# A change to a kernel

A Trainium2 kernel in raw Bass. Each change is traced through the code before it is run; then its result is given, and at the end why.

## The inputs

From the reference program:

~~~python
kernel_name = 'mk_adaln_ffn_d2_seqx_r4_50f7b5'
~~~

The reference program's inputs, by name, type and shape:

~~~text
x: float32 [64, 64, 1024]
cond_512: float32 [64, 128]
L0_cond_weights: float32 [4, 64, 64, 3]
L0_cond_biases: float32 [4, 64]
L0_cond_mod_w: float32 [4, 64, 128]
L0_cond_mod_b: float32 [4, 64]
L0_ffn_identity: float32 [1024, 1024]
L1_cond_weights: float32 [4, 64, 64, 3]
L1_cond_biases: float32 [4, 64]
L1_cond_mod_w: float32 [4, 64, 128]
L1_cond_mod_b: float32 [4, 64]
L1_ffn_W_base: float32 [1024, 1024]
L1_ffn_b_base: float32 [1024]
L1_ffn_lora_A: float32 [16, 8, 1024]
L1_ffn_lora_B: float32 [16, 1024, 8]
L1_ffn_router_W: float32 [16, 1024]
L1_ffn_router_b: float32 [16]
L1_ffn_domain_prior: float32 [16]
L1_ffn_active: int32 [4]
~~~

## The kernel

This version passes the check below. Parts that the changes do not touch are left out, as marked.

~~~python
from contextlib import ExitStack
import concourse.bass as bass
import numpy as np
from concourse import mybir
ALU = mybir.AluOpType
ACT = mybir.ActivationFunctionType
F32 = mybir.dt.float32
F32R = mybir.dt.float32r
I32 = mybir.dt.int32
AX_X = mybir.AxisListType.X
NB, C, L = 64, 64, 1024
P = 128
# ... lines 13 to 15 left out
NL, K = 4, 3
# ... lines 17 to 21 left out
CHUNKS = L // P
SCALE = 1.0 / float(np.sqrt(C * K ** 2))
EPS = 1e-8
BLUR = (0.25, 0.75)
E_TOT, E_ACT, R = 16, 4, 8
ZR = E_ACT * R
NZ = ZR + E_ACT
# ... lines 29 to 33 left out
SCALES = ("s_all", "lam1", "lam1_pairs", "lam2", "lam3", "lam4", "neg4", "beta")
PREP, PREPS = 2, 20
def half(p):
    return slice(C * p, C * p + C)
def ffn_outs(ly, pairs):
    return len(BLOCKS[ly["lora"]]) * (pairs + 1)
def block_outs(ly, pairs, e):
    return len(BLOCKS[ly["lora"]]) * pairs + e + 1
def block_cols(ly, e):
# ... lines 43 to 48 stand in the diff
    with ExitStack() as ctx:
        def sb(name, shape, dt=F32):
            return ctx.enter_context(nc.sbuf_tensor(name, shape, dt))
        def sem(name):
            return ctx.enter_context(nc.semaphore(name))
        bank = [ctx.enter_context(nc.psum_tensor(f"bank{i}", [P, 512], F32)) for i in range(8)]
# ... lines 55 to 60 left out
        ident = sb("ident", [P, P])
# ... lines 62 to 66 left out
        wt = sb("wt", [P, NL, K, C])
        blur_n = sb("blur_n", [P, 6, C])
        blur_t = sb("blur_t", [P, 6, C])
# ... lines 70 to 73 left out
        m1, m2, m3, m4 = mst[:, 0:3], mst[:, 3:7], mst[:, 7:10], mst[:, 10:14]
# ... lines 75 to 82 left out
            return bass.AP(one.tensor, one.offset, [list(one.ap[0]), [one.ap[1][0] + by, 2]] + [list(d) for d in one.ap[2:]])
        x8, y8 = (w[:, 0:2 * NB * (MH + 2)].rearrange("p (e b m) -> p e b m", e=2, b=NB) for w in win)
# ... lines 85 to 97 stand in the diff
        xraw = sb("xraw", [P, 2, L + 2])
        xres = sb("xres", [P, L])
# ... lines 100 to 140 left out
        b_t = f_in[1]
        gate = sb("gate", [P, 16])
# ... lines 143 to 148 stand in the diff
            dict(x=x1, out=a["out"], w=a["L1_cond_weights"], b=a["L1_cond_biases"],
                 mw=a["L1_cond_mod_w"], mb=a["L1_cond_mod_b"], f=a["L1_ffn_W_base"], lora=True),
        ]
        names = ("w_load mw_load params f_load0 f_load1 f_load2 f_load3 modt_acc modt s_acc s_ready w2_acc w2_ready d_acc dvar_ready dsqrt "
                 "wt_acc wt_ready ends_in ends_acc "
                 "edge_ready bias_acc bias_ready fw_acc fw_hi fw_ready chain "
                 "x_load res_load d_made x_hi x_ready w2_hi w2_low v_acc v_hi v_ready u_acc z_own z_hi z_dve z_ready t_acc g_made t_hi "
# ... lines 156 to 168 stand in the diff
            def load_params(ly):
                s = ly["s"]
                for g in range(2):
                    sp.dma_start(w_in[half(g)], ly["w"].rearrange("l o i k -> o l i k")).then_inc(s["w_load"], 16)
# ... lines 173 to 247 left out
        def _(pool):
# ... lines 249 to 263 left out
            for ly in layers:
                s = ly["s"]
                def neighbours(j, ly=ly):
                    s = ly["s"]
                    pool.wait_ge(s["x_load"], 32 * j + 32)
                    for h in range(2):
                        m0, m1 = (xraw[:, h, at:at + L].rearrange("p (n e q) -> p e n q", e=2, q=2)[:, :, :, 0] for at in (0, 2))
                        nc.gpsimd.tensor_tensor(d_f[h][:, :, :], m0, m1, ALU.subtract).then_inc(s["d_made"], 1)
# ... lines 272 to 284 left out
                def edges(j):
                    put_edge(j, 0)
                    put_edge(j, 1)
                def x_next(j):
                    pool.wait_ge(s["t_ready"], 2 * j + 2)
                    pool.wait_ge(s["t_side"], 2 * j + 2)
                    neighbours(j + 1)
                    split_low(j + 1)
                def body(j, last=False):
# ... lines 294 to 300 left out
                for i, (full, hi, lo) in enumerate(((w3_st, w3_h, w3_l), (dn_st, dn_h, dn_l), (w1_st, w1_h, w1_l))):
                    pool.wait_ge(s["split_hi"], i + 1)
                    nc.gpsimd.tensor_tensor(lo[:, :], full.rearrange("p a c -> p (a c)"), hi[:, :].bitcast(F32),
                                            ALU.subtract).then_inc(s["split_ready"], 1)
# ... lines 305 to 315 stand in the diff
        @block.scalar
        def _(act):
            def prep_wt(ly, g):
                act.wait_ge(ly["s"]["wt_acc"], g + 1)
                nc.scalar.copy(wt[:, 2 * g:2 * g + 2, :, :], bank[7][:, 0:2 * K * C].rearrange("p (l k o) -> p l k o", l=2, k=K)
                               ).then_inc(ly["s"]["wt_ready"], 1)
            def prep_sqrt(ly):
                act.wait_ge(ly["s"]["dvar_ready"], 1)
                nc.scalar.activation(dsq, dvar[:, :, :], ACT.Sqrt).then_inc(ly["s"]["dsqrt"], 1)
            def prep_m13(ly):
                act.wait_ge(zs["sta_zero"], 2)
                act.wait_ge(ly["s"]["wt_ready"], 2)
# ... lines 328 to 334 stand in the diff
                    act.wait_ge(layers[0]["s"]["split_ready"], 3)
                for p in range(2):
# ... lines 337 to 348 stand in the diff
                last.then_inc(ly["s"]["mst_ready"], 1)
            def prep_prior():
                act.wait_ge(zs["ln_in"], 1)
                nc.scalar.activation(lnp[:, :], gate[0:E_TOT, 0:1], ACT.Ln).then_inc(zs["ln_ready"], 1)
# ... lines 353 to 358 left out
            def prep(i):
# ... lines 360 to 363 left out
                elif i == 4:
# ... lines 365 to 380 stand in the diff
            def w2_high(ly, j):
                for h in range(2):
                    nc.scalar.activation(w2_h[:, :, h, :], w2_st[:, :, :], ACT.Copy,
                                         scale=ly["lam2"][:, bass.ds(2 * j + h, 1)]).then_inc(ly["s"]["w2_hi"], 1)
            for n, ly in enumerate(layers):
                s = ly["s"]
                s_all, lam1, lam1_pairs, lam2, lam3, lam4, neg4, beta = (ly[k] for k in SCALES)
                if n == 0:
# ... lines 389 to 411 stand in the diff
                    nc.scalar.copy(o_h[h][:, 1:QL + 1], xraw[:, h, 2:L:4])
                    nc.scalar.copy(d_h[h][:, :, 1:QL + 1], d_f[h][:, :, :]).then_inc(s["x_hi"], 1)
                def x_next(j, h, last):
                    act.wait_ge(s["conv_acc"], 2 * j + h + 1)
                    if not last:
                        x_high(ly, j + 1, h)
                    elif not ly["lora"]:
                        x_high(layers[1], 0, h)
                def v_high(j):
                    act.wait_ge(s["v_acc"], j + 1)
                    for h in range(2):
                        nc.scalar.activation(v_h[:, :, h, :], v_ps[:, :, h, :], ACT.Copy,
                                             scale=lam3[:, bass.ds(2 * j + h, 1)]).then_inc(s["v_hi"], 1)
                def z_high(j):
                    act.wait_ge(s["u_acc"], j + 1)
                    for i in range(2):
                        nc.scalar.activation(z_f[half(i), 0, 0:4 - i, :], u_ps[half(0), i::2, :], ACT.Copy,
                                             scale=lam1_pairs[half(0), bass.ds(j, 1)]).then_inc(s["z_own"], 1)
                    act.wait_ge(s["z_own"], 2 * j + 2)
                    nc.scalar.copy(z_h[:, 0, :, :], z_f[:, 0, :, :]).then_inc(s["z_hi"], 1)
# ... lines 432 to 446 left out
                def sum_scaled(j, h):
                    act.wait_ge(s["p_acc"], 2 * j + h + 1)
                    nc.scalar.activation(conv[h][:, 2:HL - 2:2], comp_ps[h][:, 1:QL - 1], ACT.Identity,
                                         scale=lam4[:, bass.ds(2 * j + h, 1)],
                                         bias=beta[:, bass.ds(2 * j + h, 1)]).then_inc(s["p_scaled"], 1)
                def turned_high(j, first=False):
# ... lines 453 to 462 left out
                def gate_exp(j):
                    act.wait_ge(zs["logit_ready"], j + 1)
                    nc.scalar.activation(gate[:, 8:12], gate[:, 4:8], ACT.Exp).then_inc(zs["exp_ready"], 1)
                def zt_out(j):
                    act.wait_ge(zs["zt_acc"], j + 1)
                    nc.scalar.copy(zt[0:98, :], lora_ps[0:98, 256:256 + P]).then_inc(zs["zt_ready"], 1)
                if n == 0:
# ... lines 470 to 507 stand in the diff
                    if ly["lora"]:
# ... lines 509 to 516 left out
                    x_next(j, 1, last)
# ... lines 518 to 524 stand in the diff
                    act.wait_ge(zs["bb_ready"], 1)
# ... lines 526 to 537 left out
        def _(dve):
            v = nc.vector
            stt = v.scalar_tensor_tensor
# ... lines 541 to 559 left out
            def prep_turned(ly, link):
# ... lines 561 to 564 left out
                v.tensor_copy(wsum_t[:, :, :], bank[7][0:C, :].rearrange("p (l o) -> p l o", l=NL)).then_inc(s["modt"], 1)
            def prep_styles(ly, link):
                s, s_all = ly["s"], ly["s_all"]
                dve.wait_ge(s["s_acc"], 1)
# ... lines 569 to 575 stand in the diff
                v.tensor_scalar(dvar[:, :, :], bank[6][:, 0:NL * NB].rearrange("p (l b) -> p l b", l=NL),
# ... lines 577 to 582 stand in the diff
                link(v.tensor_scalar(dtmp[:, :, :], dtmp[:, :, :], -0.5, 1.5, ALU.mult, ALU.add))
                link(v.tensor_tensor(d_all[:, :, :], dtmp[:, :, :], dsq, ALU.mult))
# ... lines 585 to 598 stand in the diff
                link(v.tensor_scalar(add3[:, :], s_all[:, 3, :], bias[:, 2:3], None, ALU.mult))
            def prep_blur_t(ly, link):
                dve.wait_ge(ly["s"]["wt_ready"], 2)
# ... lines 602 to 605 left out
                link(stt(out=blur_t[:, 1:4, :], in0=w3, scalar=BLUR[1], in1=blur_t[:, 1:4, :], op0=ALU.mult, op1=ALU.add))
# ... lines 607 to 612 stand in the diff
                link(last)
                link(stt(out=blur_n[:, 1:4, :], in0=w1n, scalar=BLUR[1], in1=blur_n[:, 1:4, :], op0=ALU.mult, op1=ALU.add))
                stt(out=blur_n[:, 2:5, :], in0=w1n, scalar=BLUR[1], in1=blur_n[:, 2:5, :], op0=ALU.mult, op1=ALU.add
                    ).then_inc(ly["s"]["blur_ready"], 1)
            def prep_w3(ly, link):
                dve.wait_ge(ly["s"]["wt_ready"], 2)
                dve.wait_ge(zs["sta_zero"], 1)
                if ly["lora"]:
                    dve.wait_ge(layers[0]["s"]["split_ready"], 3)
                for p in range(2):
# ... lines 623 to 629 stand in the diff
                    link(stt(out=down[:, at:at + 6, :], in0=blur_t[:, :, :], scalar=tap, in1=down[:, at:at + 6, :],
                             op0=ALU.mult, op1=ALU.add))
                for p in range(2):
                    last = v.tensor_copy(dn_st[half(p), p:5, :], down[half(p), p::2, :])
                link(last)
            def prep_w2(ly):
                v.tensor_copy(w2_st[half(0), 0, :], wt[half(0), 1, 2, :])
                v.tensor_copy(w2_st[half(0), 1, :], wt[half(0), 1, 0, :])
                v.tensor_copy(w2_st[half(1), 0, :], wt[half(1), 1, 1, :]).then_inc(ly["s"]["base_ready"], 1)
            def prep_split(ly, parts):
                for full, hi in ((w3_st, w3_h), (dn_st, dn_h), (w1_st, w1_h))[parts]:
                    if hi is w1_h:
                        dve.wait_ge(ly["s"]["w1_placed"], 1)
                    v.tensor_copy(hi[:, :], full.rearrange("p a c -> p (a c)")).then_inc(ly["s"]["split_hi"], 1)
# ... lines 644 to 649 stand in the diff
                v.tensor_tensor(dst[:, :], bc[2][:, :], add, ALU.add).then_inc(s["bias_ready"], 1)
# ... lines 651 to 684 left out
                v.tensor_copy(const4[:, :], bank[6][:, 256:256 + E_ACT]).then_inc(zs["ar_ready"], 1)
# ... lines 686 to 694 left out
                v.tensor_tensor(b_part[96:97, :], bias_in, bb[96:97, :].bitcast(F32), ALU.subtract).then_inc(zs["bb_ready"], 1)
            def low(dst, ps, lam, high):
                return stt(out=dst, in0=ps, scalar=lam, in1=high.bitcast(F32), op0=ALU.mult, op1=ALU.subtract)
            def w2_low(ly, j):
                for h in range(2):
                    dve.wait_ge(ly["s"]["w2_hi"], 2 * j + h + 1)
                    low(w2_l[:, :, h, :], w2_st[:, :, :], ly["lam2"][:, bass.ds(2 * j + h, 1)], w2_h[:, :, h, :]
                        ).then_inc(ly["s"]["w2_low"], 1)
            def prep(i):
# ... lines 704 to 718 left out
                elif i == 6:
                    prep_roots(ly, link)
# ... lines 721 to 729 stand in the diff
                elif i == 11:
# ... lines 731 to 765 left out
            for n, ly in enumerate(layers):
                s = ly["s"]
                s_all, lam1, lam1_pairs, lam2, lam3, lam4, neg4, beta = (ly[k] for k in SCALES)
                link = linker(n)
                dve.sem_inc(s["ffn_out"], len(BLOCKS[ly["lora"]]))
                if n == 0:
# ... lines 772 to 776 left out
                    v.memset(z_f[half(1), :, 3, :], 0.0)
# ... lines 778 to 792 stand in the diff
                                        ALU.subtract).then_inc(s["fw_ready"], 1)
                def scaled(dst, ps, lam, add, shape, tmp):
                    link(v.tensor_tensor(tmp, ps, lam.broadcast_to(shape), ALU.mult))
                    return v.tensor_tensor(dst, tmp, add.broadcast_to(shape), ALU.add)
                tm = mtmp[:, :]
                def ends_0():
# ... lines 799 to 813 left out
                def ends_1():
                    dve.wait_ge(s["ends_acc"], 1)
                    both = lambda t: t[:, :].unsqueeze(1).unsqueeze(3)
                    scaled(y8[:, :, :, 1:1 + MH], bank[4][:, :].rearrange("p (e b m) -> p e b m", e=2, m=MH), both(lam1), both(add1),
                           [P, 2, NB, MH], tm.rearrange("p (e b m) -> p e b m", e=2, m=MH)).then_inc(s["ends_in"], 1)
                    link(v.memset(z16[:, :, :, 0::2 * MH + 1], 0.0))
                def ends_2():
# ... lines 821 to 829 left out
                    link(v.memset(u16[:, :, :, 0::2 * MH + 1], 0.0))
# ... lines 831 to 837 stand in the diff
                            link(last)
                    last.then_inc(s["ends_in"], 1)
                def ends_4():
# ... lines 841 to 846 left out
                def v_low(j):
                    dve.wait_ge(s["v_hi"], 2 * j + 2)
                    for h in range(2):
                        low(v_l[:, :, h, :], v_ps[:, :, h, :], lam3[:, bass.ds(2 * j + h, 1)], v_h[:, :, h, :]
                            ).then_inc(s["v_ready"], 1)
                def z_low(j):
# ... lines 853 to 878 left out
                        v.tensor_copy(tw[h][half(1), :, :, 1, :], tw[h][half(0), :, :, 0, :].bitcast(F32)).then_inc(s["t_ready"], 1)
# ... lines 880 to 891 left out
                def turned_low(j, part):
                    ks = (slice(0, 6), slice(6, 8))[part]
                    for h in range(2):
                        dve.wait_ge(s["ct_hi"], 4 * j + 2 * part + h + 1)
                        v.tensor_tensor(ct_l[:, ks, h, :], conv_ps[h][:, :].rearrange("p (k o) -> p k o", o=C)[:, ks, :],
                                        ct_h[:, ks, h, :].bitcast(F32), ALU.subtract).then_inc(s["ct_ready"], 1)
                GSTEPS = 7
                def gates(j):
# ... lines 900 to 905 left out
                    v.tensor_scalar(gate[:, 4:8], gate[:, 0:4], gate[:, 12:13], None, ALU.subtract).then_inc(zs["logit_ready"], 1)
# ... lines 907 to 913 left out
                    v.tensor_copy(zcat[:, 2 * ZR:3 * ZR].bitcast(F32R), za[:, :])
# ... lines 915 to 939 stand in the diff
                    w2_low(ly, 1)
# ... lines 941 to 944 left out
                    conv_out(0, 0)
# ... lines 946 to 968 stand in the diff
                    if ly["lora"]:
# ... lines 970 to 978 left out
                    turned_low(j, 0)
# ... lines 980 to 986 stand in the diff
                    with dve.Fori(PREP + PREPS, NPAIR - 1) as j:
# ... lines 988 to 997 left out
        def _(pe):
            mm = nc.tensor.matmul
# ... lines 1000 to 1003 left out
            flat = lambda t: t.rearrange("p q c -> p (q c)")
# ... lines 1005 to 1029 left out
            def prep_first_turns(ly):
# ... lines 1031 to 1033 left out
                pe.wait_ge(s["w2_ready"], 2)
                prep_wt(ly, 0)
            def prep_demod(ly):
                s = ly["s"]
                pe.wait_ge(s["wt_ready"], 1)
# ... lines 1039 to 1052 stand in the diff
                              stop=(k == steps[0][-1]))
                last.then_inc(s["bias_acc"], 1)
# ... lines 1055 to 1139 left out
            def ffn_ranks(j):
                ly = layers[1]
                pe.wait_ge(zs["zt_ready"], j + 1)
                for e, (lo, hi) in enumerate(BLOCKS[True]):
                    _, skip = block_cols(ly, e)
                    mm(ffn_ps[e][:, skip:skip + hi - lo], zt[0:98, :], bb[0:98, lo:hi], start=False, stop=True,
                       skip_group_check=True).then_inc(ly["s"]["ffn_acc"], 1)
            for n, ly in enumerate(layers):
# ... lines 1148 to 1155 left out
                    prep_demod(ly)
                def turn_weights(g0, g1):
# ... lines 1158 to 1165 stand in the diff
                                pe.wait_ge(zs["bb_ready"], 1)
                            else:
                                pe.wait_ge(s["dvar_ready"], 1)
                                pe.wait_ge(s["wt_ready"], 2)
                        for k in range(4):
                            ck = 4 * (g % 2) + k
# ... lines 1172 to 1180 stand in the diff
                        last = mm(bank[4][:, :], flat(m1[:, sh, :, :]), x8[:, :, :, sh:sh + MH].rearrange("p e b m -> p (e b) m"),
                                  start=(sh == 0), stop=(sh == 2))
# ... lines 1183 to 1203 stand in the diff
                            last = mm(out4[:, :, e, :], flat(m4[:, i, :, :]), u16[:, e, :, MH * e + i:MH * e + i + 3:2],
                                      start=(e == 0 and i == 0), stop=(i == 3), skip_group_check=True)
                    last.then_inc(s["ends_acc"], 1)
                def stage_v(j):
                    pe.wait_ge(s["w2_low"], 2 * j + 2)
                    for g in range(2):
                        last = three(comp_ps[0][:, 2 * C * g:2 * C * g + 4 * C], w3_h[:, 2 * C * g:2 * C * g + P],
                                     w3_l[:, 2 * C * g:2 * C * g + P], flat4(w2_h), flat4(w2_l), g == 0, g == 1)
                    last.then_inc(s["v_acc"], 1)
                def stage_u(j):
                    pe.wait_ge(s["v_ready"], 2 * j + 2)
                    for g in range(3):
                        last = three(comp_ps[1][:, C * g:C * (g + 5)], flat(v_h[:, g, :, :]), flat(v_l[:, g, :, :]),
                                     dn_h[:, :], dn_l[:, :], g == 0, g == 2)
                    last.then_inc(s["u_acc"], 1)
                def stage_t(j):
# ... lines 1220 to 1228 left out
                def stage_conv(j, h, first=False):
                    pe.wait_ge(s["t_ready"], 2 * j + h + 1)
                    pe.wait_ge(s["t_side"], 2 * j + h + 1)
                    pe.wait_ge(s["x_ready"], 2 * j + h + 1)
                    for i, slot in enumerate((G0, G1, 4)):
                        last = conv_tap(h, comp_ps[h][:, 0:QL], slot, o_h[h][:, i:i + QL], o_l[h][:, i:i + QL], i == 0, i == 2)
# ... lines 1235 to 1240 stand in the diff
                        last = conv_tap(h, conv_ps[h][:, QL:2 * QL], slot, d_h[h][:, 1, i:i + QL], d_l[h][:, 1, i:i + QL], False, i == 1)
                    last.then_inc(s["conv_acc"], 1)
                def stage_turn(j):
                    for h in range(2):
                        pe.wait_ge(s["c_mid"], 2 * j + h + 1)
# ... lines 1246 to 1249 left out
                def turn_z(j):
                    if ly["lora"]:
                        pe.wait_ge(zs["zcat_ready"], j + 1)
                        nc.tensor.transpose(lora_ps[:, 256:256 + P], zcat[:, :], ident[:, :]).then_inc(zs["zt_acc"], 1)
# ... lines 1254 to 1307 stand in the diff
                        stage_v(j)
# ... lines 1309 to 1324 left out
                def body_lora(j, composed=False):
# ... lines 1326 to 1338 left out
                    stage_turn(j)
# ... lines 1340 to 1346 stand in the diff
                        body(j)
# ... lines 1348 to 1372 left out
~~~

## The check

Each version is built for the chip and then run in the instruction-level simulator with its race detector on. The run must end, and the outputs must be finite and agree with the reference within bounds. A version can fail by a data race, a semaphore race, a deadlock, NaN or inf, wrong values, a read of memory that it has not written, or a refusal by the build. The simulator fills memory that was never written with NaN and refuses most reads of bytes that still belong to an earlier tile.

## Change 1, to the kernel above

~~~diff
--- before.py
+++ after.py
@@ -43,6 +43,10 @@
     lo, hi = BLOCKS[ly["lora"]][e]
     first = ly["lora"] and not e
     return slice(lo + (0 if first else NZ), hi + NZ), (NZ if first else 0)
+def own(ly, g):
+    return not ly["lora"] and g % 2 == 0
+def low_count(ly, g):
+    return g + 1 if ly["lora"] else (g + 1) // 2
 def stores(pairs):
     return 16 * pairs + 16
 def build(nc, a):
@@ -85,13 +89,11 @@
         z16, u16 = (w[:, :].rearrange("p (e b m) -> p e b m", e=2, b=NB) for w in win)
         mtmp = sb("mtmp", [P, 512])
         wsum_t = mtmp[0:C, :].rearrange("i (l o) -> i l o", l=NL)
-        ssq = blur_n[:, 0:NL, :]
-        bc = [blur_n[:, i, :] for i in range(3)]
-        dtmp = ssq
         dvar = wsum
         dsq, d_all = (mtmp[:, i * NL * NB:(i + 1) * NL * NB].rearrange("p (l b) -> p l b", l=NL) for i in range(2))
         style_in = mtmp[0:NB, 0:STYLE]
         edge = sb("edge", [P, NB, 2, 2])
+        scratches = (edge[:, :, :, :].rearrange("p b g m -> p (b g m)").rearrange("p (l c) -> p l c", l=NL), blur_n[:, 0:NL, :])
         f_in = [sb(f"f_in{i}", [P, L]) for i in range(2)]
         fw_h = sb("fw_h", [P, CHUNKS, ROW], F32R)
         fw_l = sb("fw_l", [P, CHUNKS, ROW], F32R)
@@ -143,6 +145,7 @@
         za = sb("za", [P, ZR])
         zcat = sb("zcat", [P, P])
         zt = sb("zt", [P, P], F32R)
+        neg_id = zt
         layers = [
             dict(x=a["x"], out=x1, w=a["L0_cond_weights"], b=a["L0_cond_biases"],
                  mw=a["L0_cond_mod_w"], mb=a["L0_cond_mod_b"], f=a["L0_ffn_identity"], lora=False),
@@ -156,13 +159,14 @@
                  "t_ready blur_ready base_ready w1_placed mst_ready split_hi split_ready t_lo t_side p_acc p_scaled conv_acc c_mid c_edge ct_acc ct_hi ct_ready ffn_acc ffn_out stored").split()
         for n, ly in enumerate(layers):
             ly["s"] = {k: sem(f"{k}_{n}") for k in names}
-            ly["bias_ps"] = bank[5 + n]
+            ly["bias_ps"] = (bank[2], bank[6])[n]
+            ly["scratch"] = scratches[n]
             ly["s_all"] = sb(f"s_all{n}", [P, NL, NB])
             for k, width in (("lam1", NB), ("lam1_pairs", NPAIR), ("lam2", NB + 2), ("lam3", NB), ("lam4", NB), ("neg4", NB), ("beta", NB)):
                 ly[k] = sb(f"{k}_{n}", [P, width])
         zs = {k: sem(k) for k in (
             "style_load style_acc pack_ready lora_in ident_made bias_row_moved ln_in ln_ready sel_ready bt_acc bt_ready ar_acc "
-            "lora_late ar_ready bb_acc bb_ready z_acc logit_ready exp_ready zcat_ready zt_acc zt_ready gate_step sta_zero").split()}
+            "fw_rest fw_own lora_late ar_ready bb_acc bb_ready z_acc logit_ready exp_ready zcat_ready zt_acc zt_ready gate_step sta_zero").split()}
         block = ctx.enter_context(nc.Block())
         @block.sync
         def _(sp):
@@ -305,11 +309,18 @@
                 if not ly["lora"]:
                     neighbours(0)
                     split_low(0)
-                x_next(0)
-                pool.wait_ge(s["edge_ready"], 1)
-                if ly is not layers[0]:
+                if ly["lora"]:
+                    x_next(0)
+                    pool.wait_ge(s["edge_ready"], 1)
                     pool.wait_ge(layers[0]["s"]["ct_acc"], 2 * NPAIR)
-                edges(0)
+                    edges(0)
+                else:
+                    pool.wait_ge(s["t_ready"], 2)
+                    pool.wait_ge(s["t_side"], 2)
+                    neighbours(1)
+                    pool.wait_ge(s["edge_ready"], 1)
+                    edges(0)
+                    split_low(1)
                 with pool.Fori(1, NPAIR - 1) as j:
                     body(j)
                 body(NPAIR - 1, True)
@@ -328,7 +339,8 @@
                 m13 = mst[:, :, :, :].rearrange("p (g i) q c -> p g i q c", g=2)[:, :, 0:3]
                 for p in range(2):
                     nc.scalar.copy(m13[half(p), :, 1, p, :], wt[half(p), 0::2, 1, :])
-                    nc.scalar.copy(m13[half(p), :, 1 - p:3 - p, 1 - p, :], wt[half(p), 0::2, 0::2, :])
+                    last = nc.scalar.copy(m13[half(p), :, 1 - p:3 - p, 1 - p, :], wt[half(p), 0::2, 0::2, :])
+                last.then_inc(ly["s"]["mst_ready"], 1)
             def prep_w1(ly):
                 act.wait_ge(ly["s"]["w2_ready"], 2)
                 if ly["lora"]:
@@ -337,12 +349,15 @@
                     last = nc.scalar.copy(w1_st[half(p), p:p + 3, :], wk[half(p), 0, :, 0, :])
                 last.then_inc(ly["s"]["w1_placed"], 1)
             def prep_m4(ly, ps):
-                act.wait_ge(ly["s"]["blur_ready"], 1)
+                act.wait_ge(ly["s"]["blur_ready"], 2)
                 for p in ps:
                     for q in range(2):
-                        nc.scalar.copy(m4[half(p), q:q + 3, q, :], blur_t[half(p), p::2, :])
+                        last = nc.scalar.copy(m4[half(p), q:q + 3, q, :], blur_t[half(p), p::2, :])
+                if 1 in ps:
+                    last.then_inc(ly["s"]["mst_ready"], 1)
             def prep_m2(ly):
-                act.wait_ge(ly["s"]["blur_ready"], 2)
+                act.wait_ge(zs["sta_zero"], 2)
+                act.wait_ge(ly["s"]["blur_ready"], 1)
                 for p in range(2):
                     last = nc.scalar.copy(m2[half(p), p:p + 3, :, :].rearrange("p i z c -> p (i z c)"),
                                           blur_n[half(p), :, :].rearrange("p n c -> p (n c)"))
@@ -365,16 +380,16 @@
                     prep_wt(ly, 1)
                 elif i == 5:
                     prep_sqrt(ly)
-                elif i == 6:
-                    prep_m13(ly)
                 elif i == 7:
                     prep_w1(ly)
                 elif i == 9:
+                    prep_m2(ly)
+                elif i == 10:
+                    prep_m13(ly)
+                elif i == 11:
                     prep_m4(ly, (0,))
-                elif i == 10:
+                elif i == 12:
                     prep_m4(ly, (1,))
-                elif i == 11:
-                    prep_m2(ly)
                 elif i == PREPS:
                     act.wait_ge(ly["s"]["base_ready"], 2)
                     w2_high(ly, 0)
@@ -389,23 +404,34 @@
                     nc.scalar.dma_start(style_in, a["cond_512"]).then_inc(zs["style_load"], 16)
                     for g in range(2):
                         nc.scalar.dma_start(mw_in[half(g)], ly["mw"].rearrange("l c s -> c l s")).then_inc(s["mw_load"], 16)
+                    act.wait_ge(zs["ident_made"], 2)
+                    nc.scalar.activation(gate[0:1, 15:16], ident[0:1, 0:1], ACT.Sqrt)
                     act.wait_ge(zs["style_acc"], 1)
                     nc.scalar.copy(style_t[:, :], bank[5][:, 0:NB]).then_inc(s["modt"], 1)
+                    nc.scalar.activation(neg_id[:, :], ident[:, :], ACT.Copy, scale=-1.0)
                     act.wait_ge(s["modt_acc"], 1)
                     nc.scalar.copy(mw_t, bank[6][:, :].rearrange("p (l c) -> p l c", l=NL)).then_inc(s["modt"], 1)
                     act.wait_ge(s["w2_acc"], 1)
                     nc.scalar.copy(wsum_t[:, :, :], bank[7][0:C, :].rearrange("p (l o) -> p l o", l=NL)).then_inc(s["modt"], 1)
+                    prep_m2(ly)
                     prep_wt(ly, 0)
                     prep_wt(ly, 1)
+                    prep_m13(ly)
                     prep_sqrt(ly)
-                    prep_m13(ly)
                     prep_w1(ly)
-                    prep_m4(ly, (0, 1))
                 def fw_high(g0, g1):
                     for g in range(g0, g1):
                         act.wait_ge(s["fw_acc"], g + 1)
                         dst = fw_h[:, 4 * (g % 2):4 * (g % 2) + 4, NZ + (g // 2) * P:NZ + (g // 2 + 1) * P]
                         nc.scalar.copy(dst, bank[6 + g % 2][:, :].rearrange("p (k e) -> p k e", k=4)).then_inc(s["fw_hi"], 1)
+                def fw_own(g):
+                    act.wait_ge(zs["fw_rest"], g // 2 + 1)
+                    nc.scalar.copy(fw_l[:, 0:4, NZ + (g // 2) * P:NZ + (g // 2 + 1) * P],
+                                   bank[6][:, :].rearrange("p (k e) -> p k e", k=4)).then_inc(zs["fw_own"], 1)
+                def fw_halves(g):
+                    fw_high(g, g + 1)
+                    if own(ly, g):
+                        fw_own(g)
                 def x_high(ly, j, h):
                     s = ly["s"]
                     act.wait_ge(s["d_made"], 2 * j + h + 1)
@@ -470,38 +496,49 @@
                     fw_high(0, 2)
                     act.wait_ge(s["base_ready"], 2)
                     w2_high(ly, 0)
-                    prep_m2(ly)
-                v_high(0)
-                z_high(0)
-                if n == 0:
-                    fw_high(2, 4)
-                w2_high(ly, 1)
-                if n == 0:
+                    if own(ly, 0):
+                        fw_own(0)
+                    v_high(0)
+                    prep_m4(ly, (0, 1))
+                    fw_halves(2)
+                    z_high(0)
+                    fw_halves(3)
                     x_high(ly, 0, 0)
                     x_high(ly, 0, 1)
-                t_high(0)
-                if n:
+                    w2_high(ly, 1)
+                    fw_halves(4)
+                    t_high(0)
+                    fw_halves(5)
+                    act.wait_ge(s["bias_ready"], 3)
+                    sum_scaled(0, 0)
+                    fw_halves(6)
+                    fw_halves(7)
+                    sum_scaled(0, 1)
+                    x_next(0, 0, False)
+                    x_next(0, 1, False)
+                    for g in range(8, 12):
+                        fw_halves(g)
+                    turned_high(0, True)
+                    for g in range(12, 16):
+                        fw_halves(g)
+                else:
+                    v_high(0)
+                    z_high(0)
+                    w2_high(ly, 1)
+                    t_high(0)
                     sum_scaled(0, 0)
                     fw_high(0, 4)
-                    g = 4
-                else:
+                    v_high(1)
                     fw_high(4, 6)
-                    act.wait_ge(s["bias_ready"], 3)
-                    sum_scaled(0, 0)
-                    g = 6
-                v_high(1)
-                fw_high(g, g + 2)
-                sum_scaled(0, 1)
-                fw_high(g + 2, g + 4 + 2 * n)
-                g += 2 + 2 * n
-                fw_high(g + 2, g + 4)
-                z_high(1)
-                w2_high(ly, 2)
-                x_next(0, 0, False)
-                x_next(0, 1, False)
-                fw_high(g + 4, g + 8)
-                turned_high(0, True)
-                t_high(1)
+                    sum_scaled(0, 1)
+                    fw_high(6, 10)
+                    z_high(1)
+                    w2_high(ly, 2)
+                    x_next(0, 0, False)
+                    x_next(0, 1, False)
+                    fw_high(10, 16)
+                    turned_high(0, True)
+                    t_high(1)
                 def body(j, step=None, composed=False, last=False):
                     if not composed:
                         compose_high(j, step)
@@ -518,7 +555,7 @@
                     if ly["lora"]:
                         zt_out(j - 1)
                     turned_high(j)
-                body(1, None, True)
+                body(1, None, n == 1)
                 if n == 0:
                     for step in range(PREPS):
                         body(PREP + step, step)
@@ -569,7 +606,7 @@
                 dve.wait_ge(s["params"], 16 * (4 if ly["lora"] else 6))
                 link(v.tensor_tensor(s_all[:, :, :], bank[6][:, 0:NL * NB].rearrange("p (l b) -> p l b", l=NL),
                                      modb[:, :].unsqueeze(2).broadcast_to([P, NL, NB]), ALU.add))
-                v.tensor_tensor(ssq[:, :, :], s_all[:, :, :], s_all[:, :, :], ALU.mult).then_inc(s["s_ready"], 1)
+                v.tensor_tensor(ly["scratch"], s_all[:, :, :], s_all[:, :, :], ALU.mult).then_inc(s["s_ready"], 1)
             def prep_scales(ly):
                 s = ly["s"]
                 dve.wait_ge(s["d_acc"], 1)
@@ -577,6 +614,7 @@
                                 SCALE * SCALE, EPS, ALU.mult, ALU.add).then_inc(s["dvar_ready"], 1)
             def prep_roots(ly, link):
                 dve.wait_ge(ly["s"]["dsqrt"], 1)
+                dtmp = ly["scratch"]
                 link(v.reciprocal(dsq, dsq))
                 link(v.tensor_tensor(dtmp[:, :, :], dsq, dsq, ALU.mult))
                 link(v.tensor_tensor(dtmp[:, :, :], dtmp[:, :, :], dvar[:, :, :], ALU.mult))
@@ -585,14 +623,15 @@
             def prep_tables(ly, link):
                 s = ly["s"]
                 s_all, lam1, lam1_pairs, lam2, lam3, lam4, neg4, beta = (ly[k] for k in SCALES)
+                stt(out=lam2[:, 0:NB], in0=s_all[:, 1, :], scalar=SCALE, in1=s_all[:, 2, :], op0=ALU.mult, op1=ALU.mult
+                    ).then_inc(s["base_ready"], 1)
                 stt(out=lam1[:, :], in0=d_all[:, 0, :], scalar=SCALE, in1=d_all[:, 1, :], op0=ALU.mult, op1=ALU.mult)
                 for h in range(2):
                     stt(out=lam1_pairs[half(h), :], in0=d_all[half(h), 0, h::2], scalar=SCALE, in1=d_all[half(h), 1, h::2],
                         op0=ALU.mult, op1=ALU.mult)
-                stt(out=lam2[:, 0:NB], in0=s_all[:, 1, :], scalar=SCALE, in1=s_all[:, 2, :], op0=ALU.mult, op1=ALU.mult)
                 stt(out=lam3[:, :], in0=d_all[:, 2, :], scalar=SCALE, in1=s_all[:, 3, :], op0=ALU.mult, op1=ALU.mult)
                 v.tensor_scalar(neg4[:, :], d_all[:, 3, :], -0.5 * SCALE, None, ALU.mult)
-                v.tensor_scalar(lam4[:, :], d_all[:, 3, :], 0.5 * SCALE, None, ALU.mult).then_inc(s["base_ready"], 1)
+                v.tensor_scalar(lam4[:, :], d_all[:, 3, :], 0.5 * SCALE, None, ALU.mult)
                 v.tensor_scalar(add1[:, :], d_all[:, 1, :], bias[:, 0:1], None, ALU.mult)
                 v.tensor_scalar(add2[:, :], s_all[:, 2, :], bias[:, 1:2], 2.0, ALU.mult, ALU.mult)
                 v.tensor_scalar(add2q[:, :], s_all[:, 2, :], bias[:, 1:2], 0.25, ALU.mult, ALU.mult)
@@ -607,6 +646,7 @@
                 stt(out=blur_t[:, 2:5, :], in0=w3, scalar=BLUR[1], in1=blur_t[:, 2:5, :], op0=ALU.mult, op1=ALU.add
                     ).then_inc(ly["s"]["blur_ready"], 1)
             def prep_blur_n(ly, link):
+                dve.wait_ge(ly["s"]["w2_ready"], 2)
                 w1n = wk[:, 1, :, 0, :]
                 for g in range(2):
                     last = v.tensor_scalar(blur_n[:, 3 * g:3 * g + 3, :], w1n, BLUR[0], None, ALU.mult)
@@ -623,7 +663,7 @@
                     last = v.tensor_copy(w3_st[half(p), p:p + 3, :], wt[half(p), 2, :, :])
                 link(last)
             def prep_down(ly, link):
-                dve.wait_ge(ly["s"]["blur_ready"], 1)
+                dve.wait_ge(ly["s"]["blur_ready"], 2)
                 v.memset(down[:, 6:9, :], 0.0)
                 link(v.tensor_scalar(down[:, 0:6, :], blur_t[:, :, :], BLUR[0], None, ALU.mult))
                 for at, tap in ((1, BLUR[1]), (2, BLUR[1]), (3, BLUR[0])):
@@ -644,6 +684,7 @@
             def prep_bias(ly, link, i):
                 s = ly["s"]
                 dve.wait_ge(s["bias_acc"], i + 1)
+                bc = [ly["scratch"][:, k, :] for k in range(3)]
                 lam, add, dst = ((ly["lam2"][:, 0:NB], add2[:, :], bc[0]), (ly["lam3"][:, :], add3[:, :], bc[1]),
                                  (ly["lam4"][:, :], bias[:, 3:4].broadcast_to([P, NB]), ly["beta"]))[i]
                 link(v.tensor_tensor(bc[2][:, :], ly["bias_ps"][:, 0:NB], lam, ALU.mult))
@@ -721,9 +762,9 @@
                 elif i == 7:
                     prep_tables(ly, link)
                 elif i == 8:
+                    prep_blur_n(ly, link)
+                elif i == 9:
                     prep_blur_t(ly, link)
-                elif i == 9:
-                    prep_blur_n(ly, link)
                     prep_w3(ly, link)
                 elif i == 10:
                     prep_down(ly, link)
@@ -778,15 +819,12 @@
                     link(v.memset(bb[:, :].bitcast(F32), 0.0))
                     prep_squares(ly, link)
                     prep_kernels(ly, range(NL))
+                    prep_blur_n(ly, link)
                     prep_styles(ly, link)
-                    prep_blur_t(ly, link)
-                    prep_w3(ly, link)
-                    prep_scales(ly)
-                    prep_w2(ly)
-                    prep_roots(ly, link)
-                    prep_tables(ly, link)
                 def fw_low(g0, g1):
                     for g in range(g0, g1):
+                        if own(ly, g):
+                            continue
                         dve.wait_ge(s["fw_hi"], g + 1)
                         at = (slice(None), slice(4 * (g % 2), 4 * (g % 2) + 4), slice(NZ + (g // 2) * P, NZ + (g // 2 + 1) * P))
                         v.tensor_tensor(fw_l[at], bank[6 + g % 2][:, :].rearrange("p (k e) -> p k e", k=4), fw_h[at].bitcast(F32),
@@ -831,7 +869,7 @@
                 def ends_3():
                     dve.wait_ge(s["ends_acc"], 3)
                     for e in range(2):
-                        last = scaled(u16[:, e, :, 1 + 3 * e:6 + 3 * e], bank[2 + e][:, 0:5 * NB].rearrange("p (b m) -> p b m", m=5),
+                        last = scaled(u16[:, e, :, 1 + 3 * e:6 + 3 * e], bank[4 + e][:, 0:5 * NB].rearrange("p (b m) -> p b m", m=5),
                                       lam3[:, :].unsqueeze(2), add3[:, :].unsqueeze(2), [P, NB, 5],
                                       tm[:, 0:5 * NB].rearrange("p (b m) -> p b m", m=5))
                         if e == 0:
@@ -915,25 +953,39 @@
                     glink(v.tensor_copy(zcat[:, 0:ZR].bitcast(F32R), za[:, :]), 7)
                     v.tensor_tensor(zcat[:, ZR:2 * ZR], za[:, :], zcat[:, 0:ZR], ALU.subtract).then_inc(zs["zcat_ready"], 1)
                 if n == 0:
+                    ends_0()
+                    prep_w2(ly)
+                    prep_scales(ly)
+                    prep_w3(ly, link)
                     prep_split(ly, slice(0, 1))
+                    prep_roots(ly, link)
+                    prep_tables(ly, link)
                     w2_low(ly, 0)
+                    prep_blur_t(ly, link)
                     prep_down(ly, link)
-                    prep_split(ly, slice(1, 3))
-                    prep_blur_n(ly, link)
+                    prep_split(ly, slice(1, 2))
                     v_low(0)
-                    ends_0()
+                    prep_split(ly, slice(2, 3))
+                    ends_1()
                     fw_low(0, 2)
                     prep_bias(ly, link, 0)
                     z_low(0)
+                    prep_bias(ly, link, 1)
+                    ends_2()
                     fw_low(2, 4)
-                    prep_bias(ly, link, 1)
+                    t_low(0)
+                    prep_bias(ly, link, 2)
+                    ends_3()
+                    fw_low(4, 6)
+                    conv_out(0, 0)
+                    ends_4()
+                    fw_low(6, 8)
+                    conv_out(0, 1)
                     w2_low(ly, 1)
-                    t_low(0)
-                    ends_1()
-                    fw_low(4, 6)
-                    prep_bias(ly, link, 2)
-                    conv_out(0, 0)
-                    g = 6
+                    fw_low(8, 12)
+                    for part in range(2):
+                        turned_low(0, part)
+                    fw_low(12, 16)
                 else:
                     v_low(0)
                     z_low(0)
@@ -946,23 +998,21 @@
                     fw_low(0, 2)
                     ends_1()
                     fw_low(2, 4)
-                    g = 4
-                v_low(1)
-                ends_2()
-                fw_low(g, g + 2 + 2 * n)
-                conv_out(0, 1)
-                g += 2 + 2 * n
-                fw_low(g, g + 2)
-                ends_3()
-                fw_low(g + 2, g + 4)
-                z_low(1)
-                w2_low(ly, 2)
-                fw_low(g + 4, g + 6)
-                ends_4()
-                fw_low(g + 6, g + 8)
-                for part in range(2):
-                    turned_low(0, part)
-                t_low(1)
+                    v_low(1)
+                    ends_2()
+                    fw_low(4, 8)
+                    conv_out(0, 1)
+                    fw_low(8, 10)
+                    ends_3()
+                    fw_low(10, 12)
+                    z_low(1)
+                    w2_low(ly, 2)
+                    fw_low(12, 14)
+                    ends_4()
+                    fw_low(14, 16)
+                    for part in range(2):
+                        turned_low(0, part)
+                    t_low(1)
                 def body(j, step=None, composed=False):
                     if not composed:
                         compose_low(j)
@@ -980,7 +1030,7 @@
                     for e in range(len(BLOCKS[ly["lora"]])):
                         ffn_result(ly, j - 1, e)
                     turned_low(j, 1)
-                body(1, None, True)
+                body(1, None, n == 1)
                 if n == 0:
                     for step in range(PREPS):
                         body(PREP + step, step)
@@ -1039,14 +1089,14 @@
                 prep_wt(ly, 1)
                 pe.wait_ge(s["s_ready"], 1)
                 for l in range(NL):
-                    last = mm(bank[6][:, l * NB:(l + 1) * NB], wsum_t[:, l, :], ssq[half(0), l, :], start=True, stop=True)
+                    last = mm(bank[6][:, l * NB:(l + 1) * NB], wsum_t[:, l, :], ly["scratch"][half(0), l, :], start=True, stop=True)
                 last.then_inc(s["d_acc"], 1)
             def prep_bias(ly, i):
                 s = ly["s"]
+                bc = [ly["scratch"][:, k, :] for k in range(2)]
+                pe.wait_ge(s["mst_ready"], i + 1)
                 if i:
                     pe.wait_ge(s["bias_ready"], i)
-                else:
-                    pe.wait_ge(s["mst_ready"], 1)
                 steps = (((1, 3), m2, add1), (range(3), m3, bc[0]), (range(4), m4, bc[1]))[i]
                 for k in steps[0]:
                     last = mm(ly["bias_ps"][:, 0:NB], flat(steps[1][:, k, :, :]), steps[2][:, :], start=(k == steps[0][0]),
@@ -1158,8 +1208,10 @@
                     for g in range(g0, g1):
                         ec = g // 2
                         pe.wait_ge(s[f"f_load{ec % 4}"], 16 * (ec // 4 + 1))
-                        if g >= 2:
-                            pe.wait_ge(s["fw_ready"], g - 1)
+                        if g >= 2 and own(ly, g - 2):
+                            pe.wait_ge(zs["fw_own"], g // 2)
+                        elif g >= 2:
+                            pe.wait_ge(s["fw_ready"], low_count(ly, g - 2))
                         elif g == 0:
                             if ly["lora"]:
                                 pe.wait_ge(s["bias_ready"], 3)
@@ -1172,9 +1224,20 @@
                             last = nc.tensor.transpose(bank[6 + g % 2][:, k * P:(k + 1) * P],
                                                        f_rows[ec % 4][:, 256 * (ck // 2) + ck % 2:256 * (ck // 2) + 256:2], ident[:, :])
                         last.then_inc(s["fw_acc"], 1)
+                def rest(g):
+                    if own(ly, g):
+                        pe.wait_ge(s["fw_hi"], g + 1)
+                        mm(bank[6][:, :].rearrange("p (k e) -> p k e", k=4), neg_id[:, :],
+                           fw_h[:, 0:4, NZ + (g // 2) * P:NZ + (g // 2 + 1) * P], start=False, stop=True,
+                           skip_group_check=True).then_inc(zs["fw_rest"], 1)
+                def weights(g0, g1):
+                    for g in range(g0, g1):
+                        turn_weights(g, g + 1)
+                        if g % 2:
+                            rest(g - 1)
                 def ends_1():
                     pe.wait_ge(s["ends_in"], 1)
-                    pe.wait_ge(s["mst_ready"], 1)
+                    pe.wait_ge(s["mst_ready"], 2)
                     if n:
                         pe.wait_ge(layers[0]["s"]["ffn_out"], ffn_outs(layers[0], NPAIR))
                     for sh in range(3):
@@ -1183,21 +1246,20 @@
                     last.then_inc(s["ends_acc"], 1)
                 def ends_2():
                     pe.wait_ge(s["ends_in"], 2)
-                    pe.wait_ge(s["bias_ready"], 3)
                     for i, (q, sh) in enumerate(((1, 1), (0, 0), (1, 0), (0, -1))):
                         last = mm(bank[4 + q][:, 0:6 * NB], flat(m2[:, i, :, :]), slide(y8, 1 + sh, 1, 1, 3),
                                   start=(i < 2), stop=(i >= 2))
                     last.then_inc(s["ends_acc"], 1)
                 def ends_3():
                     pe.wait_ge(s["ends_in"], 3)
-                    pe.wait_ge(s["c_mid"], 2)
                     for e in range(2):
                         for sh in range(3):
-                            last = mm(bank[2 + e][:, 0:5 * NB], flat(m3[:, sh, :, :]), z16[:, e, :, 3 * e + sh:3 * e + sh + 5],
+                            last = mm(bank[4 + e][:, 0:5 * NB], flat(m3[:, sh, :, :]), z16[:, e, :, 3 * e + sh:3 * e + sh + 5],
                                       start=(sh == 0), stop=(sh == 2))
                     last.then_inc(s["ends_acc"], 1)
                 def ends_4():
                     pe.wait_ge(s["ends_in"], 4)
+                    pe.wait_ge(s["mst_ready"], 3)
                     out4 = bank[4][:, 0:4 * NB].rearrange("p (b e m) -> p b e m", e=2, m=2)
                     for e in range(2):
                         for i in range(4):
@@ -1235,6 +1297,8 @@
                     last.then_inc(s["p_acc"], 1)
                     if not first:
                         pe.wait_ge(s["ct_ready"], 4 * j)
+                    elif not ly["lora"] and not h:
+                        pe.wait_ge(s["bias_ready"], 3)
                     for i, slot in enumerate((0, 2, 4)):
                         conv_tap(h, conv_ps[h][:, 0:QL], slot, d_h[h][:, 0, i:i + QL], d_l[h][:, 0, i:i + QL], i == 0, i == 2)
                     for i, slot in enumerate((1, 3)):
@@ -1254,54 +1318,64 @@
                 if ly["lora"]:
                     pe.wait_ge(zs["bias_row_moved"], 16)
                 if n == 0:
-                    turn_weights(0, 2)
-                pe.wait_ge(s["split_ready"], 1)
-                stage_v(0)
-                if n == 0:
+                    ends_1()
+                    weights(0, 2)
+                    pe.wait_ge(s["split_ready"], 1)
+                    stage_v(0)
                     prep_bias(ly, 0)
+                    turn_weights(2, 3)
+                    rest(2)
+                    pe.wait_ge(s["split_ready"], 2)
+                    stage_u(0)
+                    prep_bias(ly, 1)
+                    turn_weights(3, 4)
+                    ends_2()
+                    pe.wait_ge(s["split_ready"], 3)
+                    stage_t(0)
+                    turn_weights(4, 5)
+                    rest(4)
+                    prep_bias(ly, 2)
+                    turn_weights(5, 6)
+                    ends_3()
+                    stage_conv(0, 0, True)
+                    weights(6, 8)
+                    ends_4()
+                    stage_conv(0, 1, True)
+                    weights(8, 12)
+                    stage_turn(0)
+                    weights(12, 16)
+                    pe.wait_ge(zs["fw_own"], CHUNKS)
                 else:
+                    pe.wait_ge(s["split_ready"], 1)
+                    stage_v(0)
                     ffn(layers[0], NPAIR - 1, 0, 12)
-                pe.wait_ge(s["split_ready"], 2)
-                stage_u(0)
-                if n == 0:
-                    turn_weights(2, 4)
-                    prep_bias(ly, 1)
-                else:
+                    pe.wait_ge(s["split_ready"], 2)
+                    stage_u(0)
                     ffn(layers[0], NPAIR - 1, 12, 24)
-                pe.wait_ge(s["split_ready"], 3)
-                stage_t(0)
-                if n:
+                    pe.wait_ge(s["split_ready"], 3)
+                    stage_t(0)
                     ffn(layers[0], NPAIR - 1, 24, 48)
                     stage_conv(0, 0, True)
                     turn_weights(0, 2)
                     ends_1()
                     turn_weights(2, 4)
-                    g = 4
-                else:
-                    ends_1()
+                    pe.wait_ge(s["t_ready"], 2)
+                    pe.wait_ge(s["p_scaled"], 1)
+                    stage_v(1)
+                    ends_2()
                     turn_weights(4, 6)
-                    prep_bias(ly, 2)
-                    stage_conv(0, 0, True)
-                    g = 6
-                pe.wait_ge(s["t_ready"], 2)
-                pe.wait_ge(s["p_scaled"], 1)
-                stage_v(1)
-                ends_2()
-                turn_weights(g, g + 2)
-                stage_conv(0, 1, True)
-                turn_weights(g + 2, g + 2 + 2 * n)
-                g += 2 + 2 * n
-                turn_weights(g, g + 2)
-                ends_3()
-                turn_weights(g + 2, g + 4)
-                pe.wait_ge(s["p_scaled"], 2)
-                stage_u(1)
-                turn_weights(g + 4, g + 6)
-                ends_4()
-                turn_weights(g + 6, g + 8)
-                stage_turn(0)
-                stage_t(1)
-                pe.wait_ge(s["fw_ready"], 2 * CHUNKS)
+                    stage_conv(0, 1, True)
+                    turn_weights(6, 10)
+                    ends_3()
+                    turn_weights(10, 12)
+                    pe.wait_ge(s["p_scaled"], 2)
+                    stage_u(1)
+                    turn_weights(12, 14)
+                    ends_4()
+                    turn_weights(14, 16)
+                    stage_turn(0)
+                    stage_t(1)
+                pe.wait_ge(s["fw_ready"], low_count(ly, 2 * CHUNKS - 1))
                 pe.wait_ge(s["edge_ready"], 1)
                 def body(j, step=None, composed=False):
                     if not composed:
@@ -1340,7 +1414,7 @@
                     ffn(ly, j - 1, 60, 72)
                     ffn_ranks(j - 1)
                 if n == 0:
-                    body(1, None, True)
+                    body(1)
                     for step in range(PREPS):
                         body(PREP + step, step)
                     with pe.Fori(PREP + PREPS, NPAIR) as j:
~~~

### Trace

1. Hunks in order.
- Helpers `own` and `low_count`: layer 0 with even g goes a new way, and layer 0 `fw_ready` counts halve.
- `ssq`, `bc`, `dtmp` leave `blur_n`. `scratches` gives layer 0 the bytes of `edge`, layer 1 `blur_n[:, 0:NL, :]`.
- `neg_id = zt`; layer 0 `bias_ps` moves from bank 5 to bank 2; new semaphores `fw_rest`, `fw_own`.
- Pool: layer 0 start unrolled, `split_low(1)` after `edges(0)`.
- ACT: `mst_ready` now rises three times (m2, m13, m4); prep steps renumbered; a Sqrt into `gate[0:1, 15:16]`; `neg_id` written; `fw_own`, `fw_halves`; layer 0 start reordered; `body(1)` no longer composed for layer 0.
- DVE: scratch renamed; lam2 carries the `base_ready` increment; `prep_blur_n` before `prep_blur_t`; `prep_down` waits `blur_ready` 2; `prep_w2`, `prep_scales`, `prep_w3`, `prep_roots`, `prep_tables` move behind `ends_0`; `ends_3` reads banks 4 and 5.
- PE: bias waits `mst_ready` i+1; new `rest` and `weights`; waits of ends_1..4 altered; layer 0 start reordered.

2. Scratch in `edge`. Layer 0 writes it in `prep_styles`; PE reads it before `d_acc`; `prep_roots` follows `prep_scales`, which waits `d_acc`, so that reuse is ordered. `prep_bias(2)` waits `bias_acc` 3 before the DVE reaches `ends_3` and `ends_4`, so PE is done with bc[1] by then. Whether `ends_0` touches `edge` stands in left-out lines.

3. Scratch in `blur_n` for layer 1. Step 8 writes blur_n after roots (6) and tables (7). The later bc writes wait `bias_acc` 1, PE waits `mst_ready` 1 for that, and the first increment is ACT's m2 copy. The copy of blur_n is thus complete before bc overwrites it.

4. Is add1 written before PE reads it in layer 0? `prep_m2` now waits only `blur_ready` 1, which comes before the tables. PE, however, runs `stage_v(0)` first, with `pe.wait_ge(s["w2_low"], 2 * j + 2)`, and `w2_low(ly, 0)` follows `prep_tables` on the DVE. lam3 and lam1_pairs are covered through `v_acc` and `u_acc` in the same chain.

5. `base_ready` reaches 2 from `prep_w2` and the lam2 instruction, both DVE. ACT's `w2_high` reads only w2_st and lam2, which both precede the count.

6. Banks. Bias in bank 2: ends_3 has left banks 2 and 3, and `stage_conv(0,0,True)` waits `bias_ready` 3 before its conv_ps writes. Ends in banks 4 and 5: ends_3 waits `ends_in` 3. The inside of DVE `ends_2` is partly left out; the count matches the old protocol.

7. Deadlock walk for layer 0. PE: ends_1 needs ends_in 1 and mst_ready 2; ACT gives m2 (after blur_n) and m13 (after wt_ready 2). g=0, 1 need dvar_ready, given by `prep_scales`. ACT `fw_high(0,2)`, then `w2_high`, then `fw_own(0)` on fw_rest 1. g=2 waits fw_own 1; g=3 waits low_count(1)=1; g=5 waits low_count(3)=2, met by fw_low(2,4) after ends_2, which PE issues before it. Middle: g=8 waits fw_own 4. Last: g=15 waits low_count(13)=7; the final waits are fw_own 8 and low_count(15)=8. Every count is reachable and no cycle appears.

8. `rest`. Four transposes fill bank 6, then `mm(... neg_id ..., start=False ...)` must add to all 512 columns. The Trainium skill's PSUM page says a first_mm clears the bits of the whole bank, and that packed transposes with that flag are harmless only because nothing accumulates. If each `nc.tensor.transpose` carries it, columns 0..383 would be overwritten with -fw_h. The flag that `transpose` sets is not in the printed lines, so this stays a possible fault (wrong values), not a proven one. neg_id itself is written by ACT well before fw_hi 1, which PE waits on.

9. `prep_w2` in its new place. It reads `wt[half(0), 1, 2, :]`, `wt[half(0), 1, 0, :]` and `wt[half(1), 1, 1, :]`, and its body holds no wait. The writer is ACT: `nc.scalar.copy(wt[:, 2 * g:2 * g + 2, :, :], ...).then_inc(ly["s"]["wt_ready"], 1)`, where g=0 covers l=0 and 1. What orders the two?
Before the change the DVE ran `prep_blur_t`, whose first line is `dve.wait_ge(ly["s"]["wt_ready"], 2)`, ahead of `prep_w2`. Now the DVE order is prep_blur_n (waits w2_ready 2), prep_styles (waits s_acc 1 and params), ends_0, prep_w2, prep_scales (waits d_acc), prep_w3 (waits wt_ready 2).
The waits that would cover wt, d_acc and wt_ready, both come after `prep_w2`.

10. Could an earlier wait cover it indirectly? `w2_ready` 2 is what PE awaits before `prep_wt(ly, 0)`, so it precedes the transposes that feed wt. `s_ready` is the DVE's own signal, awaited by `prep_demod` only after `pe.wait_ge(s["wt_ready"], 1)`; `s_acc` is awaited by the DVE before raising it. The s_acc matmuls stand in left-out lines; they need the modulation values, not wt, and the printed wait for wt_ready 1 opens `prep_demod`. `ends_0` is left out too; its printed role is to give ends_in 1 for x8, and nothing printed ties it to wt.

11. Timing. ACT now puts `prep_m2(ly)` before `prep_wt(ly, 0)`: it waits blur_ready 1, which the DVE raises just before `prep_styles`, then does two copies, then waits wt_acc 1. On the DVE, prep_styles and ends_0 run in that time. So the wt write was pushed later while its read was pulled earlier. The engines run unsynchronised without a semaphore, as the Trainium skill's overview states. A race detector needs no unlucky timing here; if the read really came first, it would meet unwritten wt.

12. Remaining: the Sqrt into gate column 15 waits ident_made 2, whose increments are unseen. zt is rewritten only in layer 1 after zt_acc, later than PE's last `rest`. `prep_m4` and `prep_down` wait blur_ready 2, both increments being DVE's.

13. Weighing. The moved `prep_w2` lost the wt_ready wait that stood in front of it, and no printed line replaces it; only an unseen wait in `ends_0` or before s_acc could. The written-bit question in step 8 would show as wrong values, later in the run. The forecast is a data race on wt between ACT's copy and the DVE's read, met first.

Verdict before the run: it fails with a data race (chance of passing: 27 in 100).

### Result

The version failed with a data race.

~~~text
RaceCondition: Single-core race (core 0)
READ(wt) without proper synchronization with prior op WRITE(wt) which is Activation instruction #11, but this READ is only synchronized with Activation instructions through #7.
Prior Instruction I-408 : ACT TensorCopy wait:S[wt_acc_0]>=1 out=[dt.float32@wt_set:[[768, 128], [1, 384]]] in=[dt.float32@bank7_set:[[512, 128], [1, 384]]]  update:S[wt_ready_0]++1
Current Instruction I-1872 : DVE TensorCopy out=[dt.float32@w2_st_set:[[128, 64], [1, 64]]] in=[dt.float32@wt_set+320:[[768, 64], [1, 64]]] 
~~~

## Trying a fix

Step 9 found it: I-408 is ACT's `prep_wt` copy raising `wt_ready_0` to 1, and I-1872 the first copy of `prep_w2`, reading `wt`+320. A repair can make the DVE await that count; inside `prep_w2` the wait covers all three reads, all of l=1, in both layers.

~~~diff
--- before.py
+++ after.py
@@ -674,4 +674,5 @@
                 link(last)
             def prep_w2(ly):
+                dve.wait_ge(ly["s"]["wt_ready"], 1)
                 v.tensor_copy(w2_st[half(0), 0, :], wt[half(0), 1, 2, :])
                 v.tensor_copy(w2_st[half(0), 1, :], wt[half(0), 1, 0, :])
~~~

Count 1 marks the ACT copy that covers l=0 and 1, so the reads become ordered. No cycle appears: ACT needs `blur_ready` 1, already raised, and `sta_zero` 2, then PE's transposes. That `sta_zero` wait also reaches the DVE through the new one, ahead of the `w2_st` writes. The risk lies behind it: `rest` may overwrite instead of add, if each transpose clears bank 6's bits, and `ends_0` may use `mtmp` too early. Chance of passing: 66 in 100.

The patched version gave wrong values.

~~~text
output 0 (64, 64, 1024): relative error 3.548e-01 (under 2e-2 is asked for); farthest at (56, 60, 122): 0.8027454018592834 for 6.660967826843262
~~~

### A second try, on top of the first

The race is gone; a fault it hid now shows, the one step 8 left open. Output 0 is off by 3.548e-01. Added line `rest` sums -fw_h onto bank 6 with `start=False`, which needs set bits in all 512 columns. Likely each of the four `transpose` calls clears the bank's bits, so after k=3 only columns 384..511 add. Columns 0..383 become -fw_h, `fw_own` copies that as fw_l, and hi plus lo is zero for k=0..2 of each even g. Position 122 fits: an even row below 256 has ck=0. A repair that keeps `rest` as it is must keep all four blocks' bits set. Plain matmuls against `ident`, with `start` only at k=0, do so: later blocks find clear bits, overwrite and set them. Changing `start` in `rest` alone would not make it add to columns 0..383.

~~~diff
--- before.py
+++ after.py
@@ -1223,6 +1223,7 @@
                         for k in range(4):
                             ck = 4 * (g % 2) + k
-                            last = nc.tensor.transpose(bank[6 + g % 2][:, k * P:(k + 1) * P],
-                                                       f_rows[ec % 4][:, 256 * (ck // 2) + ck % 2:256 * (ck // 2) + 256:2], ident[:, :])
+                            last = mm(bank[6 + g % 2][:, k * P:(k + 1) * P],
+                                      f_rows[ec % 4][:, 256 * (ck // 2) + ck % 2:256 * (ck // 2) + 256:2], ident[:, :],
+                                      start=(k == 0), stop=True, skip_group_check=True)
                         last.then_inc(s["fw_acc"], 1)
                 def rest(g):
~~~

A matmul of the strided rows with the identity gives the same transposed block, one nonzero product per element, and no semaphore count moves. All 512 columns are then set when `rest` adds -fw_h, leaving the low part. The risks are a build rule on these operands, a check on the reopened group, or another source of the wrong values in left-out lines. The place of the farthest error speaks for this cause. Chance of passing: 77 in 100.

The patched version passed the check.

The last run bears the second cause out: with all four blocks' bits kept, the values agree. That each `transpose` clears the bank's bits is inferred from this, since the flag it sets is not printed. A clear removes bits and not data, so the transposed columns were lost only when `rest` overwrote them. The patch cures the fault and keeps the subtraction in `rest`; the patched version was not run on a chip. It gives up the transposes of `turn_weights` for plain matmuls, in layer 1 and odd g too, where no `rest` follows and the run shows no need. The place of the farthest error was only weak evidence: `ck` picks columns of `f_rows`, and it is `L0_ffn_identity`, by its name an identity, that makes such a column an output position. The worry over `mtmp` in `ends_0` guessed at left-out lines; no run showed it.

## Why change 1 failed

Engines run in parallel and meet only through semaphores, so a block that holds no wait is protected only by the waits in front of it: here those of `prep_blur_t`, `prep_w3` and `prep_scales`, until the move. A chip could load stale weights into `w2_st`; not run.

The second rule is on the Trainium skill's PSUM page: a matmul with `first_mm` clears the written bits of its whole bank, on the quadrants that it writes, and a later one without it adds only where a bit is set.

The trace in hindsight. The forecast was right, by the right cause. Step 9 decided it, by listing the DVE waits ahead of `prep_w2`; step 10 looked for indirect cover but rested on the left-out lines of `ends_0` and the s_acc matmuls. The message settles that doubt: cover ended at Activation #7.

Step 8's doubt about `start=False` in `rest` was a second, real fault. The race hid it; with the race mended, it showed as the wrong values that steps 8 and 13 had named, and setting `start` only at k=0 ended it.

To carry over. When a block is moved earlier on an engine's queue, list the waits of the blocks it used to follow, and check that each buffer it reads or writes is still ordered after its earlier users on other engines, by a wait before the access or by a chain of waits. Before a matmul is made to add onto a PSUM bank, check which instruction last cleared that bank's written bits, and whether every column to be added to has been written by a matmul since.
